# A change to a kernel

A Trainium2 kernel in raw Bass. Each change is traced through the code before it is run; then its result is given, and at the end why.

## The inputs

The reference program's inputs, by name, type and shape:

~~~text
x: float32 [32, 64, 256]
ctx_2048: float32 [32, 64, 256]
mask_BxS2_bk0: bool [32, 64]
g_xattn: float32 [2]
g_ffn: float32 [2]
L0_xattn_Wh: float32 [2, 128, 128]
L0_xattn_wg_w: float32 [256, 256]
L0_xattn_wo_w: float32 [256, 256]
L0_xattn_gn_gamma: float32 [256]
L0_xattn_gn_beta: float32 [256]
L0_ffn_gate_w: float32 [32, 256]
L0_ffn_bias_corr: float32 [32]
L0_ffn_up_w: float32 [32, 128, 256]
L0_ffn_down_w: float32 [32, 256, 128]
L0_ffn_shared_up_w: float32 [512, 256]
L0_ffn_shared_down_w: float32 [256, 512]
L1_ffn_w_gate: float32 [1024, 256]
L1_ffn_w_up: float32 [1024, 256]
L1_ffn_w_down: float32 [256, 1024]
L1_ffn_ln_weight: float32 [1024]
~~~

## The kernel

This version passes the check below. Parts that the changes do not touch are left out, as marked.

~~~python
from contextlib import ExitStack
import concourse.bass as bass
import numpy as np
from concourse import mybir
F32 = mybir.dt.float32
F16 = mybir.dt.float16
BF16 = mybir.dt.bfloat16
U32 = mybir.dt.uint32
I32 = mybir.dt.int32
U8 = mybir.dt.uint8
ALU = mybir.AluOpType
ACT = mybir.ActivationFunctionType
AX = mybir.AxisListType
P = 128
B, S, D = 32, 64, 256
# ... lines 16 to 18 left out
K = D // P
# ... lines 20 to 23 left out
I = 1024
NI = I // P
NG = E // 2
ROUTE_SCALE = 2.5
GN_EPS, LN_EPS, RMS_EPS, Q_EPS = 1e-3, 1e-5, 1e-6, 1e-5
ROUND = 1.5 * 2.0 ** 23
NEG = -1.6e31
# ... lines 31 to 37 stand in the diff
    def at(self, per=1, plus=0):
        if self.j is None:
            return self.c * per + plus
        assert self.c * per + plus >= 0
        return self.j * (2 * per) + (self.c * per + plus)
    def below(self, n):
        return self.j is None and self.c < n
def run_steps(eng, n, stages):
# ... lines 46 to 48 left out
    def step(t):
        for lag, stage in stages:
            if 0 <= t - lag < n:
                stage(Item(t - lag), (t - lag) % 2)
    for t in range(first):
        step(t)
    if turns:
        with eng.Fori(0, turns) as j:
            for k in range(2):
                for lag, stage in stages:
                    stage(Item(first + k - lag, j), (first + k - lag) % 2)
    for t in range(first + 2 * turns, n + top):
        step(t)
def slot_free(done, i, per=1):
    return [] if i.below(2) else [(done, i.at(per, -per))]
def free(done, i, per=1, plus=0):
    return [] if i.below(1) else [(done, i.at(per, plus))]
def landed(i, s):
    return i.at(8, 16 - 8 * s)
def landed_before(done, i, s):
    return [] if i.below(2) else [(done, i.at(8, -8 * s))]
def build(nc, a, out):
    with ExitStack() as ctx:
        def sb(name, shape, dt=F32):
            return ctx.enter_context(nc.sbuf_tensor(name, shape, dt))
        def sem(name):
            return ctx.enter_context(nc.semaphore(name))
        psum = ctx.enter_context(nc.psum_tensor("psum", [P, 8, 512], F32))
        xn_dram = nc.dram_tensor("xn_dram", (T, D), F32, kind="Internal").ap()
        ye_dram = nc.dram_tensor("ye_dram", (E * CAP, D), F32, kind="Internal").ap()
# ... lines 79 to 81 left out
        ones = sb("ones", [P, P], BF16)
        onesf = sb("onesf", [P, P])
        iota_c = sb("iota_c", [P, P], F16)
        iota_e = sb("iota_e", [P, E])
        tokid = sb("tokid", [P, NT])
# ... lines 87 to 92 stand in the diff
        wg = sb("wg", [P, K, D])
        wo = sb("wo", [P, K, D])
        gnp = sb("gnp", [P, 2, K])
        gateT = sb("gateT", [P, K, E])
        biasc = sb("biasc", [P, E])
        shup = sb("shup", [P, K, HS])
        shdn = sb("shdn", [P, NHS, D])
        upT = sb("upT", [P, E, K, P])
        dnT = sb("dnT", [P, E, D])
        gates = sb("gates", [P, 4])
        tg = sb("tg", [P, 4])
        q_w = sb("q_w", [P, 3, K * I], BF16)
# ... lines 105 to 110 stand in the diff
        ctx_all = sb("ctx_all", [P, NT, D])
        ctxT_all = sb("ctxT_all", [P, K, T])
        big = sb("big", [P, 2, NT * D])
        v_all = big[:, 0, :].rearrange("p (n d) -> p n d", n=NT)
        xhT_all = big[:, 1, :].rearrange("p (k t) -> p k t", k=K)
        gath = big[:, 0, :].rearrange("p (s r d) -> p s r d", s=2, r=8)
        wraw = big[:, :, :].rearrange("p a n -> p (a n)")[:, 2 * NT * D - 3 * K * I:].rearrange("p (w n) -> p w n", w=3)
# ... lines 118 to 122 left out
        mvx = sb("mvx", [P, 2, 2, 2])
        vex = sb("vex", [P, 2, 2])
        rsx = sb("rsx", [P, 2, 2])
        xn = sb("xn", [P, 2, 2, D])
        xnT = sb("xnT", [P, 2, K, 2 * P])
        zr = sb("zr", [P, 2, 2, D])
# ... lines 129 to 170 left out
        yr = rh[:, :, 0:2 * D].rearrange("p s (t d) -> p s t d", t=2)
        smx = sb("smx", [P, 2, 2])
        nmx = sb("nmx", [P, 2, 2])
        pexp = rh[:, 0, 0:4 * P].rearrange("p (s t m) -> p s t m", s=2, t=2)
        psumr = sb("psumr", [P, 2, 2])
        prec = sb("prec", [P, 2, 2])
        prt = sb("prt", [P, 2, 2])
# ... lines 178 to 185 stand in the diff
        xqT = rh[:, 0, 4 * P:8 * P].bitcast(BF16).rearrange("p (s k t) -> p s k t", s=2, k=K)
        upf = upT[:, :, :, :].rearrange("p e k h -> p (e k h)")
        sg = upf[:, 0:2048].rearrange("p (s i) -> p s i", s=2)
        hh = upf[:, 2048:4096].rearrange("p (s i) -> p s i", s=2)
        hw = upf[:, 4096:6144].rearrange("p (s i) -> p s i", s=2)
# ... lines 191 to 193 left out
        hq = dnf[:, 2048:4096].rearrange("p (s i) -> p s i", s=2)
        hqT = dnf[:, 0:1024].bitcast(BF16).rearrange("p (s i) -> p s i", s=2)
        mnegb = shup[0:2, :, :].rearrange("p k n -> p (k n)").bitcast(BF16).rearrange("p (n a m) -> p n a m", n=NT, a=2)
        sst = sb("sst", [P, 2, 1])
        msq = sb("msq", [P, 2, 1])
        rq = sb("rq", [P, 2, 1])
        ham = sb("ham", [P, 2, 1])
        hs1 = sb("hs1", [P, 2, 4])
        c_in = sem("consts_in")
        c_x = [sem(f"x_in{i}") for i in range(2)]
        c_cr = [sem(f"ctxT_ring_in{i}") for i in range(2)]
        c_ctx = sem("ctx_in")
        c_w2 = sem("phase2_weights_in")
# ... lines 207 to 214 stand in the diff
        st1, rs1, xh1 = sem("stats1"), sem("rstd1"), sem("normed1")
        t1, xhT1 = sem("transposed1"), sem("xhT_copied")
        pt1, ptc1 = sem("proj1"), sem("proj_copied")
        v1, vc1 = sem("values"), sem("values_copied")
        s1 = sem("scores1")
        am, at, bd = sem("a_matrix"), sem("a_transposed"), sem("a_blocks")
# ... lines 221 to 230 left out
        t3, xeT3, u3, hr3 = sem("xe_transposed"), sem("xeT_copied"), sem("h_ready"), sem("h_relu")
        ht3, h23, yd3, yc3 = sem("h_transposed"), sem("h_squared"), sem("ye_ready"), sem("ye_copied")
        yst = [sem(f"ye_stored{i}") for i in range(2)]
        gin = [[sem(f"rows_gathered{i}_{r}") for r in range(2)] for i in range(2)]
# ... lines 235 to 243 stand in the diff
        ost = [sem(f"out_stored{i}") for i in range(2)]
        wait_values = {e.engine: [e.alloc_register(f"wait_value{n}") for n in range(4)]
                       for e in (nc.scalar, nc.vector, nc.gpsimd)}
        def hold(eng, *waits):
            waits = [(s, v) for s, v in waits if not isinstance(v, int) or v > 0]
            if eng.engine in wait_values and any(not isinstance(v, int) for _, v in waits):
                regs = iter(wait_values[eng.engine])
                values = []
                for _, v in waits:
                    if not isinstance(v, int):
                        reg = next(regs)
                        eng.reg_mov(reg, v)
                        v = reg
                    values.append(v)
                eng.wait_ge(half_ok, 1)
                waits = [(s, v) for (s, _), v in zip(waits, values)]
            for s, v in waits:
                eng.wait_ge(s, v)
# ... lines 262 to 265 left out
        def xt(i, t):
            return x_all[:, bass.ds(i.at(2, t), 1), :].rearrange("p a d -> p (a d)")
        def bank(b, *shape):
            v = psum[:, b, :]
            if len(shape) == 2:
                return v.rearrange("p (a b) -> p a b", a=shape[0])
            return v
        block = ctx.enter_context(nc.Block())
        @block.sync
        def _(sp):
# ... lines 276 to 317 left out
            sp.dma_start(lnw, a["lnw"].to_broadcast([P, I])).then_inc(c_lnw, 16)
            ov = out.rearrange("(n p) d -> p n d", p=P)
            def store_out(i, s):
                hold(sp, (fo, i.at(2, 2)))
# ... lines 322 to 326 left out
        def _(pl):
            pl.memset(mhalf[:, :], -0.5).then_inc(half_ok, 1)
            pl.dma_start(gates[:, :], a["gates"].to_broadcast([P, 4])).then_inc(gates_in, 16)
            pl.dma_start(msk[:, :, :], a["mask"]).then_inc(mask_in, 16)
# ... lines 331 to 336 stand in the diff
            pl.memset(sel[:, :], 1.0).then_inc(half_ok, 1)
            pl.wait_ge(half_ok, 2)
            pl.affine_select(out=sel[:, :], in_=sel[:, :], compare_op=ALU.is_ge, fill=0.0, base=0,
                             pattern=[[1, P]], channel_multiplier=-S).then_inc(half_ok, 1)
# ... lines 341 to 343 left out
            def rstd(stats, val, mvb, veb, rsb, eps, done):
                def stage(i, s):
                    hold(pl, (stats, val(i)))
                    pl.tensor_scalar(veb[:, s, :], mvb[:, s, :, 1], eps, None, ALU.add).then_inc(done, 1)
                    hold(pl, (done, i.at(2, 1)))
                    pl.tensor_tensor(rsb[:, s, :], veb[:, s, :], mhalf[:, 0:2], ALU.pow).then_inc(done, 1)
                return stage
            run_steps(pl, NP, [(0, rstd(st1, lambda i: i.at(4, 4), mv, ve, rs, LN_EPS, rs1))])
            def square_shared(i, s):
                hold(pl, (rl2, i.at(1, 1)))
                pl.tensor_tensor(rh[:, s, :], rh[:, s, :], rh[:, s, :], ALU.mult).then_inc(sq2, 1)
            run_steps(pl, NP, [
                (0, rstd(sto, lambda i: i.at(4, 4), mv, ve, rs, GN_EPS, rso)),
                (2, square_shared),
                (1, rstd(x2, lambda i: i.at(5, 5), mvx, vex, rsx, LN_EPS, rs2))])
            pl.wait_ge(su2, NP)
            pl.wait_ge(mask_in, 16)
            for b in range(2):
                ins = pl.tensor_scalar(mnegb[:, :, b, :], msk8[:, :, :], -1.0, -NEG, ALU.add, ALU.mult)
            ins.then_inc(mk, 1)
            pl.wait_ge(mk, 1)
            pl.affine_select(out=mnegb, in_=mnegb, compare_op=ALU.is_equal, fill=NEG, base=0,
# ... lines 366 to 369 left out
            def gather_tokens(i, s):
                hold(pl, *slot_free(t3, i))
                pl.tensor_copy(tix[:, s, :], idxi[:, tiles(i)]).then_inc(tixs, 1)
                hold(pl, (tixs, i.at(1, 1)))
# ... lines 374 to 378 left out
            pl.wait_ge(wqs, 3 * NG)
            for s in range(2):
                pl.wait_ge(yst[s], 16 * NG // 2)
            def rows(part):
                def stage(i, s):
                    if part == 0:
                        hold(pl, *slot_free(c4, i, 12))
                        pl.tensor_copy(rix[:, s, :], dst_all[:, tiles(i), :].rearrange("p t k -> p (t k)"))\
                          .then_inc(rixs, 1)
                        hold(pl, (rixs, i.at(1, 1)))
                    for r in range(2 * part, 2 * part + 2):
                        pl.indirect_dma_start(
                            out=gath[:, s, r, :], out_offset=None, in_=ye_dram[:, :],
# ... lines 392 to 408 stand in the diff
                return act.activation(dst_ap, src, func, **kw).then_inc(done, 1)
            act.wait_ge(gates_in, 16)
            act.activation(tg[:, :], gates[:, :], ACT.Tanh).then_inc(tg_ok, 1)
            act.wait_ge(gram_ps, 1)
            act.activation(gram[:, :, :], bank(0)[:, 0:H * HD].rearrange("p (h e) -> p h e", h=H), ACT.Copy)\
               .then_inc(gram_sb, 1)
            def p1_v(i, s):
                hold(act, (v1, i.at(1, 1)))
                copy_to(v_all[:, tiles(i), :], bank(1, 2, D), vc1)
# ... lines 418 to 421 left out
            def affine(i, s):
                hold(act, (zt2, i.at(1, 1)), *slot_free(wy2, i))
# ... lines 424 to 427 left out
            def copy_xnT(i, s):
                hold(act, (t2, i.at(1, 1)), *slot_free(su2, i))
                copy_to(xnT[:, s, :, :], bank(2, K, 2 * P), xnT2)
            def tanh_logits(i, s):
                hold(act, (lg2, i.at(1, 1)), *free(ra, i, RA))
                copy_to(lgt[:, :], bank(5)[:, 0:2 * E], lt2, ACT.Tanh, scale=0.5)
            def relu_shared(i, s):
                hold(act, (su2, i.at(1, 1)), *slot_free(sd2, i))
# ... lines 436 to 438 left out
            def copy_xeT(i, s):
                hold(act, (t3, i.at(1, 1)), *slot_free(u3, i))
                copy_to(xeT[:, s, :, :], bank(2, K, 2 * P), xeT3)
            def square_h(i, s):
                hold(act, (ht3, i.at(1, 1)), *slot_free(yd3, i))
# ... lines 444 to 448 left out
            def copy_x2T(i, s):
                hold(act, (t4, i.at(1, 1)), *slot_free(sc4, i))
                copy_to(xnT[:, s, :, :], bank(4, K, 2 * P), xT4)
            def exps(i, s):
                hold(act, (mx4, i.at(2, 2)), *slot_free(pt4, i))
                for t in range(2):
                    ins = act.activation(pexp[:, s, t, :], bank(5)[:, t * P:(t + 1) * P], ACT.Exp, scale=SM_SCALE,
                                         bias=nmx[:, s, t:t + 1], accum_out=psumr[:, s, t:t + 1])
                ins.then_inc(ex4, 1)
            def copy_pT(i, s):
                hold(act, (pt4, i.at(1, 1)), *slot_free(ro4, i))
                copy_to(pT[:, s, :], bank(4)[:, 0:2 * P], pc4)
            def copy_xqT(i, s):
                hold(act, (t5, i.at(1, 1)), *slot_free(gu, i, 2))
                copy_to(xqT[:, s, :, :], bank(4, K, 2 * P), qT5, ACT.Identity, bias=mround[:, :])
            def silu(t):
                def stage(i, s):
                    hold(act, (gu, i.at(2, t + 1)), *free(hd, i, 2, t - 1))
                    act.activation(sg[:, t, :].rearrange("p (b n) -> p b n", b=2), psum[:, 0:2, :], ACT.Silu,
                                   scale=cgs[:, s, t:t + 1]).then_inc(sl, 1)
                return stage
# ... lines 470 to 476 stand in the diff
                def stage(i, s):
# ... lines 478 to 487 stand in the diff
                return pe.matmul(o, l, r, start=first, stop=last, skip_group_check=True)
            pe.wait_ge(half_ok, 4)
            pe.wait_ge(c_in, 16 * 4)
            for h in range(H):
# ... lines 492 to 495 left out
            def p1_v(i, s):
                n16 = landed(i, s)
                hold(pe, (c_cr[s], n16), *free(vc1, i))
                for t in range(2):
                    for h in range(H):
                        ins = mm_(bank(1, 2, D)[:, t, h * HD:(h + 1) * HD],
                                  cring[:, s, h, t * P:(t + 1) * P], wh[:, h, :])
                ins.then_inc(v1, 1)
            def p1_t(i, s):
                hold(pe, (xh1, i.at(2, 2)), *free(xhT1, i))
# ... lines 506 to 510 left out
            def p1_p(i, s):
                hold(pe, (xhT1, i.at(1, 1)), *free(ptc1, i))
# ... lines 513 to 528 left out
            def p2_o(i, s):
                hold(pe, *free(z2, i, 2))
                for h in range(H):
                    ins = mm_(bank(0, 2, D)[:, :, h * HD:(h + 1) * HD], bda[:, h, :],
                              v_all[:, tiles(i), h * HD:(h + 1) * HD])
                ins.then_inc(o2, 1)
            def p2_w(i, s):
                hold(pe, *free(wy2, i))
# ... lines 537 to 541 left out
            def p2_zt(i, s):
                hold(pe, (z2, i.at(2, 2)), *slot_free(xnT2, i))
# ... lines 544 to 548 left out
            def p2_y(i, s):
                hold(pe, (wy2, i.at(1, 1)), *slot_free(sa2, i))
                for t in range(2):
                    for k in range(K):
                        ins = mm_(bank(4, 2, D)[:, t, :], wyT[:, s, k, t * P:(t + 1) * P], wo[:, k, :],
# ... lines 554 to 563 left out
            def p2_lg(i, s):
                hold(pe, (xnT2, i.at(1, 1)), *free(lt2, i))
# ... lines 566 to 570 left out
            def p2_su(i, s):
                hold(pe, *free(rl2, i))
# ... lines 573 to 577 left out
            def p2_sd(i, s):
                last = i.j is None and i.c == NP - 1
                hold(pe, (sq2, i.at(1, 1)), (x2, i.at(5, 1 if last else 6)))
                for t in range(2):
                    for n in range(NHS):
                        ins = mm_(bank(4, 2, D)[:, t, :],
# ... lines 584 to 586 left out
            def p2_pos(i, s):
                hold(pe, (ra, i.at(RA, RA_MASK)), *free(rb, i, RB), *free(ia2, i))
# ... lines 589 to 594 left out
            def p2_ix(i, s):
                hold(pe, (rb, i.at(RB, RB)), *free(ia2, i))
# ... lines 597 to 605 left out
            def p3_t(i, s):
                n16 = landed(i, s)
                hold(pe, (xg[2 * s], n16), (xg[2 * s + 1], n16), *free(xeT3, i))
# ... lines 609 to 613 left out
            def p3_u(i, s):
                hold(pe, (xeT3, i.at(1, 1)), *free(hr3, i))
# ... lines 616 to 621 left out
            def p3_ht(i, s):
                hold(pe, (hr3, i.at(1, 1)), *free(h23, i))
# ... lines 624 to 626 left out
            def p3_d(i, s):
                hold(pe, (h23, i.at(1, 1)), *slot_free(yc3, i))
                for e in range(2):
                    w = dnT[:, bass.ds(i.at(2, e), 1), :]
                    ins = mm_(bank(s, 2, D)[:, e, :], h2T[:, s, 0, e * P:(e + 1) * P],
# ... lines 632 to 637 left out
            def x2t(i, s):
                hold(pe, (xn4, i.at(2, 2)), *free(qT5, i))
# ... lines 640 to 644 left out
            def score(i, s):
                hold(pe, (xT4, i.at(1, 1)), *free(ex4, i))
# ... lines 647 to 653 left out
                ins.then_inc(sc4, 1)
            def pt(i, s):
                hold(pe, (ex4, i.at(1, 1)), (xT4, i.at(1, 1)))
                for t in range(2):
# ... lines 658 to 670 stand in the diff
                                           xq[:, s, t, k * P:(k + 1) * P], ident[:, :])
                ins.then_inc(t5, 1)
            def gateup(t):
                def stage(i, s):
                    hold(pe, (qT5, i.at(1, 1)), *([] if i.below(1) and t == 0 else [(sl, i.at(2, t)), (hd, i.at(2, t))]),
                         *(free(fo, i, 2, -1) if t == 0 else []))
                    for w in range(2):
                        for b in range(2):
                            for k in range(K):
                                ins = mm_(psum[:, 2 * w + b, :], xqT[:, s, k, t * P:(t + 1) * P],
                                          q_w[:, w, k * I + b * 512:k * I + (b + 1) * 512], k == 0, k == K - 1)
                    ins.then_inc(gu, 1)
                return stage
            def hqt(t, b):
                def stage(i, s):
                    first = i.below(1) and t == 0 and b == 0
                    hold(pe, (hqd, i.at(2, t + 1)), *([] if first else [(hc, i.at(4, 2 * t + b))]))
                    for c in range(4):
                        ins = pe.transpose(bank(7)[:, c * P:(c + 1) * P],
                                           hq[:, t, (4 * b + c) * P:(4 * b + c + 1) * P], ident[:, :])
                    ins.then_inc(ht, 1)
                return stage
            def down(t):
                def stage(i, s):
                    last = i.j is None and i.c == NP - 1
                    hold(pe, (hc, i.at(4, 2 * t + 2)), (sl, i.at(2, 4 if t and not last else 2)),
                         *free(fo, i, 2, t - 1))
                    for c in range(NI):
                        ins = mm_(bank(t)[:, 0:D], hqT[:, t, c * P:(c + 1) * P],
                                  q_w[:, 2, c * D:(c + 1) * D], c == 0, c == NI - 1)
                    ins.then_inc(dwn, 1)
                return stage
            pe.wait_ge(c_ctx, 32)
            pe.wait_ge(mk, 2)
            pe.wait_ge(wqs, 3 * NG)
# ... lines 706 to 709 left out
        def _(dve):
            class Chain:
                def __init__(self, s_, i, per):
                    self.s, self.i, self.per, self.n = s_, i, per, 0
# ... lines 714 to 728 stand in the diff
                n16 = landed(i, s)
                hold(dve, (c_x[s], n16))
                c = Chain(st1, i, 4)
                stats(c, lambda t: xt(i, t), s, bn, mv)
                c.end()
            def normalise(rsem, src, s, i, mvb, rsb, done, dest, *waits):
                hold(dve, (rsem, i.at(2, 2)), *waits)
                for t in range(2):
                    dve.tensor_scalar(dest[:, s, t, :], src(t), mvb[:, s, t, 0:1], rsb[:, s, t:t + 1],
                                      ALU.subtract, ALU.mult).then_inc(done, 1)
            def xtile(i):
                return lambda t: xt(i, t)
            def p1_norm(i, s):
                normalise(rs1, xtile(i), s, i, mv, rs, xh1, xn, (st1, i.at(4, 4)), *slot_free(t1, i))
            def p1_pt(i, s):
                hold(dve, (pt1, i.at(1, 1)), *slot_free(s1, i))
# ... lines 745 to 747 left out
            dve.tensor_tensor(amat[:, :, 0:S], bank(3)[0:S, 0:H * S].rearrange("p (h t) -> p h t", h=H),
                              dn[:, :, :], ALU.mult).then_inc(am, 1)
            dve.wait_ge(am, 1)
            dve.scalar_tensor_tensor(amat[:, :, S:2 * S], amat[:, :, 0:S], -1.0, amat[:, :, 0:S],
                                     ALU.mult, ALU.max).then_inc(am, 1)
# ... lines 753 to 762 left out
            def o_stats(i, s):
                hold(dve, (o2, i.at(1, 1)))
                c = Chain(sto, i, 4)
                stats(c, lambda t: bank(0, 2, D)[:, t, :], s, bn, mv)
                c.end()
            def z(i, s):
                normalise(rso, lambda t: bank(0, 2, D)[:, t, :], s, i, mv, rs, z2, zr, (sto, i.at(4, 4)), *slot_free(zt2, i))
            def wy(i, s):
                hold(dve, (aff, i.at(1, 1)), (w2, i.at(1, 1)), *slot_free(y2, i))
                dve.scalar_tensor_tensor(wyT[:, s, :, :], bank(3, K, 2 * P), 0.0, tr[:, s, :, :],
                                         ALU.max, ALU.mult).then_inc(wy2, 1)
            def x1(i, s):
                hold(dve, (y2, i.at(1, 1)))
                c = Chain(x2, i, 5)
                c(dve.scalar_tensor_tensor(x_all[:, tiles(i), :], bank(4, 2, D), tg[:, 0:1], x_all[:, tiles(i), :],
                                           ALU.mult, ALU.add))
                c.sync()
                stats(c, xtile(i), s, bnx, mvx)
                c.end()
            def xn_(i, s):
                st = landed_before(xnst[s], i, s)
                normalise(rs2, xtile(i), s, i, mvx, rsx, xn2, xn, (x2, i.at(5, 5)), *slot_free(t2, i), *st)
            def shared(i, s):
                hold(dve, (sd2, i.at(1, 1)))
                dve.scalar_tensor_tensor(x_all[:, tiles(i), :], bank(4, 2, D), tg[:, 2:3], x_all[:, tiles(i), :],
                                         ALU.mult, ALU.add).then_inc(sa2, 1)
            def route_a(i, s):
                hold(dve, (lt2, i.at(1, 1)))
                c = Chain(ra, i, RA)
                c(dve.tensor_scalar(sig[:, :, :], lgt[:, :].rearrange("p (t e) -> p t e", t=2), 0.5, 0.5,
                                    ALU.mult, ALU.add))
                c.sync()
                c(dve.tensor_tensor(sc[:, :, :], sig[:, :, :], biasc[:, None, :].to_broadcast([P, 2, E]), ALU.add))
                c.sync()
                v = sc[:, :, :].rearrange("p t (g m) -> p (t g) m", g=G)
                c(dve.tensor_tensor(psm[:, :, 0:2], v[:, :, 0:4:2], v[:, :, 1:4:2], ALU.add))
                c(dve.tensor_tensor(psm[:, :, 2:4], v[:, :, 0:2], v[:, :, 2:4], ALU.add))
                c(dve.tensor_tensor(psm[:, :, 4:5], v[:, :, 0:1], v[:, :, 3:4], ALU.add))
                c(dve.tensor_tensor(psm[:, :, 5:6], v[:, :, 1:2], v[:, :, 2:3], ALU.add))
# ... lines 802 to 815 left out
                c(dve.tensor_reduce(gm[:, :], eqg[:, :, :, :].rearrange("p t g k -> p (t g) k"), AX.X, ALU.add))
                c.sync()
                c(dve.tensor_tensor(msc[:, :, :].rearrange("p t (g m) -> p (t g) m", g=G), v,
                                    gm[:, :, None].to_broadcast([P, 2 * G, E // G]), ALU.mult))
# ... lines 820 to 831 left out
                with nc.allow_low_precision(reason="sums of at most one 1"):
                    c(dve.tensor_reduce(mm[:, :, :], oh[:, :, :, :].rearrange("p t k e -> p t e k"), AX.X, ALU.add))
                assert c.n == RA_MASK, c.n
                c(dve.tensor_tensor(wsel[:, :, :, :], oh[:, :, :, :],
                                    sig[:, :, None, :].to_broadcast([P, 2, TOPK, E]), ALU.mult))
                c.sync()
                c(dve.tensor_reduce(w4[:, :, :], wsel[:, :, :, :], AX.X, ALU.add))
                c.sync()
                c(dve.tensor_reduce(wden[:, :, 0], w4[:, :, :], AX.X, ALU.add))
                c.sync()
                c(dve.tensor_scalar(wden[:, :, :], wden[:, :, :], 1e-20, None, ALU.add))
                c.sync()
                c(dve.reciprocal(wrec[:, :, :], wden[:, :, :]))
                c.sync()
                c(dve.tensor_tensor(wn[:, :, :], w4[:, :, :], wrec[:, :, :].to_broadcast([P, 2, TOPK]), ALU.mult))
                c.sync()
                c(dve.tensor_scalar(wn[:, :, :], wn[:, :, :], tg[:, 2:3], ROUTE_SCALE, ALU.mult, ALU.mult))
                c.end()
            def route_b(i, s):
                hold(dve, (pos2, i.at(1, 1)), (ra, i.at(RA, RA)), *free(ix2, i))
                c = Chain(rb, i, RB)
                pos = bank(1)[:, 0:2 * E].rearrange("p (t e) -> p t e", t=2)
                c(dve.tensor_tensor(wsel[:, :, :, :], oh[:, :, :, :],
                                    pos[:, :, None, :].to_broadcast([P, 2, TOPK, E]), ALU.mult))
                c(dve.tensor_tensor(mcum[:, :], mcum[:, :], mm[:, 0, :], ALU.add))
                c.sync()
                c(dve.tensor_tensor(mcum[:, :], mcum[:, :], mm[:, 1, :], ALU.add))
                c(dve.tensor_reduce(posk[:, :, :], wsel[:, :, :, :], AX.X, ALU.add))
# ... lines 860 to 863 left out
                c(dve.tensor_tensor(wk_all[:, tiles(i), :], wn[:, :, :], vald[:, :, :], ALU.mult))
                c(dve.scalar_tensor_tensor(dst_all[:, tiles(i), :], eif[:, :, :], float(CAP), dst[:, :, :],
                                           ALU.mult, ALU.add))
                c(dve.tensor_tensor(te[:, :, :], oh[:, :, :, :].rearrange("p t k e -> p t (k e)"),
                                    tokid[:, tiles(i), None].to_broadcast([P, 2, TOPK * E]), ALU.mult))
# ... lines 869 to 872 left out
            def add_slots(i, s):
                hold(dve, (ix2, i.at(1, 1)), *free(ia2, i))
                dve.tensor_tensor(idxf[:, :], bank(1)[:, 2 * E:3 * E], idxf[:, :], ALU.add).then_inc(ia2, 1)
            dve.wait_ge(c_w2, 16 * 11)
            dve.wait_ge(tg_ok, 1)
# ... lines 878 to 881 left out
            def relu_h(i, s):
                hold(dve, (u3, i.at(1, 1)), *slot_free(ht3, i))
                dve.tensor_scalar(hr[:, s, 0, :], bank(3)[:, 0:2 * P], 0.0, None, ALU.max).then_inc(hr3, 1)
            def copy_y(i, s):
                st = landed_before(yst[s], i, s)
                hold(dve, (yd3, i.at(1, 1)), *st)
                dve.tensor_copy(yr[:, s, :, :], bank(s, 2, D)).then_inc(yc3, 1)
            dve.wait_ge(wq_s, 1)
# ... lines 890 to 896 stand in the diff
                v = wraw[:, :, cols]
                c = Chain(wqs, i, 3)
                c(dve.tensor_tensor(v, v, winv[:, :, None].to_broadcast([P, 3, n]), ALU.mult))
                c.sync()
                c(dve.tensor_scalar(v, v, ROUND, ROUND + 1.0, ALU.add, ALU.min))
                c.sync()
                c(dve.tensor_scalar(q_w[:, :, cols], v, ROUND - 1.0, ROUND, ALU.max, ALU.subtract))
                c.end()
            run_steps(dve, NG, [(1, relu_h), (0, ternary), (2, copy_y)])
            def combine(i, s):
                c = Chain(c4, i, 12)
# ... lines 908 to 960 stand in the diff
                    dve.scalar_tensor_tensor(hh[:, t, :].rearrange("p (b n) -> p b n", b=2), psum[:, 2:4, :],
                                             cus[:, s, t:t + 1], sg[:, t, :].rearrange("p (b n) -> p b n", b=2),
                                             ALU.mult, ALU.mult).then_inc(hd, 1)
                return stage
            def hw_(t):
                def stage(i, s):
                    hold(dve, (hd, i.at(2, t + 1)))
                    dve.tensor_tensor(hw[:, t, :], hh[:, t, :], lnw[:, :], ALU.mult).then_inc(hwd, 1)
                    hold(dve, (hwd, i.at(4, 2 * t + 1)))
                    dve.tensor_reduce(ham[:, t, :], hw[:, t, :], AX.X, ALU.max, apply_absolute_value=True)\
                       .then_inc(hwd, 1)
# ... lines 972 to 1002 stand in the diff
    expo = idx[None, :] - idx[:, None]
    d = np.where(expo[None] <= 0, gam[:, None, None] ** np.minimum(expo, 0)[None], np.float32(0)).astype(np.float32)
    d = d / np.sqrt(d.sum(axis=-1))[:, None, :]
    return np.ascontiguousarray((d / np.sqrt(np.float32(HD))).astype(np.float32).transpose(1, 0, 2))
def kernel(**inputs):
# ... lines 1008 to 1013 left out
    def blocks(w, rows=P):
        return cont(w.reshape(-1, rows, w.shape[-1]).transpose(1, 0, 2))
    feeds = {
        "x": cont(v["x"].reshape(T, D)),
        "ctx": cont(v["ctx_2048"].reshape(T, D)),
        "ctxT": cont(v["ctx_2048"].reshape(T, D).T),
# ... lines 1020 to 1033 left out
        "w_gate": blocks(cont(v["L1_ffn_w_gate"].T)).reshape(P, K * I),
        "w_up": blocks(cont(v["L1_ffn_w_up"].T)).reshape(P, K * I),
        "w_down": blocks(cont(v["L1_ffn_w_down"].T)).reshape(P, K * I),
# ... lines 1037 to 1049 left out
    out = nc.dram_tensor("out_0_dram", (T, D), F32, kind="ExternalOutput").ap()
    build(nc, aps, out)
    r = _run(nc, [arrays], core_ids=[0])
    return r.results[0]["out_0_dram"].reshape(B, S, D)
~~~

## The check

Each version is built for the chip and then run in the instruction-level simulator with its race detector on. The run must end, and the outputs must be finite and agree with the reference within bounds. A version can fail by a data race, a semaphore race, a deadlock, NaN or inf, wrong values, a read of memory that it has not written, or a refusal by the build. The simulator fills memory that was never written with NaN and refuses most reads of bytes that still belong to an earlier tile.

## Change 1, to the kernel above

~~~diff
--- before.py
+++ after.py
@@ -31,7 +31,6 @@
 SM_SCALE = 1.0 / 16.0
 RA, RA_MASK = 29, 22
 RB = 17
-QQ = 9
 class Item:
     def __init__(self, c, j=None):
         self.c, self.j, self.slot = c, j, c % 2
@@ -87,6 +86,7 @@
         sel = sb("sel", [2, P], BF16)
         mhalf = sb("mhalf", [P, 4])
         mround = sb("mround", [P, 1])
+        mone = sb("mone", [P, 2])
         wh = sb("wh", [P, H, HD])
         whT = sb("whT", [P, H, HD])
         gram = sb("gram", [P, H, HD])
@@ -105,6 +105,8 @@
         wabs = sb("wabs", [P, 4])
         wmean = sb("wmean", [P, 3])
         winv = sb("winv", [P, 3])
+        wdown = sb("wdown", [P, 1])
+        table = sb("table", [P, 1])
         msk = sb("msk", [2, NT, S // 4], I32)
         msk8 = msk[:, :, :].bitcast(U8)
         x_all = sb("x_all", [P, NT, D])
@@ -178,8 +180,8 @@
         pT = rh[:, 1, 0:4 * P].rearrange("p (s m) -> p s m", s=2)
         x3n = zr
         amx = sb("amx", [P, 2, 2])
+        qc = sb("qc", [P, 2, 2])
         qs = sb("qs", [P, 2, 2])
-        dq = sb("dq", [P, 2, 2])
         cgs = sb("cgs", [P, 2, 2])
         cus = sb("cus", [P, 2, 2])
         xq = tr
@@ -207,8 +209,9 @@
         c_w3 = sem("expert_weights_in")
         c_w4 = sem("ffn_weights_in")
         c_lnw = sem("ln_weight_in")
-        tixs, rixs, wqs, fsc = sem("token_index"), sem("row_index"), sem("ternary_steps"), sem("final_scale")
-        hqs = [sem(f"h_quant_steps{t}") for t in range(2)]
+        tixs, rixs, wqs = sem("token_index"), sem("row_index"), sem("ternary_steps")
+        hss = [sem(f"h_scale_steps{t}") for t in range(2)]
+        rws, xsc, tbl = sem("read_weight"), sem("x_scale_steps"), sem("table_loads")
         half_ok = sem("half_ok")
         gates_in, tg_ok = sem("gates_in"), sem("tanh_of_gates")
         gram_ps, gram_sb = sem("gram_ps"), sem("gram_sb")
@@ -235,9 +238,9 @@
         c4, rs4, xn4 = sem("combined"), sem("x2_rstd"), sem("x2_normed")
         t4, xT4, sc4, mx4, ex4 = sem("x2_transposed"), sem("x2T_copied"), sem("scores4"), sem("scores_max"), sem("exp_done")
         pt4, pc4, ro4, x34 = sem("p_transposed"), sem("pT_copied"), sem("read_out"), sem("x3_stats")
-        rs5, q5, t5, qT5 = sem("x3_rstd"), sem("x3_quant"), sem("xq_transposed"), sem("xqT_copied")
+        rs5, qa5, q5, t5, qT5 = sem("x3_rstd"), sem("x3_absmax"), sem("x3_quant"), sem("xq_transposed"), sem("xqT_copied")
         gu, sl, hd, ssd = sem("gate_up"), sem("silu_done"), sem("h_done"), sem("h_sumsq")
-        hwd, ms, rr, hqd = sem("hw_done"), sem("mean_square"), sem("h_rstd"), sem("h_quant")
+        hwd, hqd = sem("hw_done"), sem("h_quant")
         ht, hc, dwn, fo = sem("hq_transposed"), sem("hqT_copied"), sem("down_ready"), sem("x4_ready")
         wq_a, wq_s, wq_r, wq_g = sem("w_abs"), sem("w_total"), sem("w_scale"), sem("w_quant")
         mask_in, mk = sem("mask_in"), sem("mask_ready")
@@ -331,6 +334,7 @@
             pl.memset(ones[:, :], 1.0)
             pl.memset(onesf[:, :], 1.0)
             pl.memset(mround[:, :], -ROUND)
+            pl.memset(mone[:, :], -1.0)
             pl.memset(mcum[:, :], 0.0)
             pl.memset(idxf[:, :], 0.0)
             pl.memset(bda[:, :, :], 0.0)
@@ -392,17 +396,43 @@
                             in_offset=bass.IndirectOffsetOnAxis(ap=rix[:, s, r:r + 1], axis=0),
                             bounds_check=E * CAP - 1, oob_is_err=False).then_inc(gin[s][r // TOPK], 16)
                 return stage
-            def rms(t):
-                def stage(i, s):
-                    hold(pl, (ssd, i.at(2, t + 1)), *free(hqd, i, 2, t - 1))
-                    pl.tensor_scalar(msq[:, t, :], sst[:, t, :], 1.0 / I, RMS_EPS, ALU.mult, ALU.add).then_inc(ms, 1)
-                    hold(pl, (ms, i.at(2, t + 1)))
-                    pl.tensor_tensor(rq[:, t, :], msq[:, t, :], mhalf[:, 0:1], ALU.pow).then_inc(rr, 1)
-                return stage
+            def read_weight(i, s):
+                hold(pl, (ex4, i.at(1, 1)))
+                pl.tensor_scalar(prt[:, s, :], smx[:, s, :], NEG / 2, tg[:, 1:2], ALU.is_gt, ALU.mult).then_inc(rws, 1)
+                pl.tensor_tensor(prec[:, s, :], psumr[:, s, :], mone[:, :], ALU.pow).then_inc(rws, 1)
+                hold(pl, (rws, i.at(3, 2)))
+                pl.tensor_tensor(prt[:, s, :], prt[:, s, :], prec[:, s, :], ALU.mult).then_inc(rws, 1)
+            def x_scale(i, s):
+                hold(pl, (qa5, i.at(3, 3)), *slot_free(hd, i, 2))
+                pl.tensor_scalar(qc[:, s, :], amx[:, s, :], Q_EPS, 1.0 / 127.0, ALU.max, ALU.mult).then_inc(xsc, 1)
+                hold(pl, (xsc, i.at(4, 1)))
+                pl.tensor_tensor(qs[:, s, :], qc[:, s, :], mone[:, :], ALU.pow).then_inc(xsc, 1)
+                pl.tensor_scalar(cgs[:, s, :], qc[:, s, :], wmean[:, 0:1], None, ALU.mult).then_inc(xsc, 1)
+                pl.tensor_scalar(cus[:, s, :], qc[:, s, :], wmean[:, 1:2], None, ALU.mult).then_inc(xsc, 1)
+            def h_scale(t):
+                def stage(i, s):
+                    def step(n):
+                        hold(pl, (hss[t], i.at(6, n)))
+                    hold(pl, (ssd, i.at(2, t + 1)), (hwd, i.at(4, 2 * t + 2)), *free(fo, i, 2, t - 1))
+                    pl.tensor_scalar(msq[:, t, :], sst[:, t, :], 1.0 / I, RMS_EPS, ALU.mult, ALU.add)\
+                      .then_inc(hss[t], 1)
+                    step(1)
+                    pl.tensor_tensor(rq[:, t, :], msq[:, t, :], mhalf[:, 0:1], ALU.pow).then_inc(hss[t], 1)
+                    step(2)
+                    pl.tensor_scalar(hs1[:, t, 0:1], ham[:, t, :], rq[:, t, :], Q_EPS, ALU.mult, ALU.max)\
+                      .then_inc(hss[t], 1)
+                    step(3)
+                    pl.tensor_tensor(hs1[:, t, 1:2], hs1[:, t, 0:1], mone[:, 0:1], ALU.pow).then_inc(hss[t], 1)
+                    step(4)
+                    pl.tensor_scalar(hs1[:, t, 2:3], hs1[:, t, 1:2], rq[:, t, :], 127.0, ALU.mult, ALU.mult).then_inc(hss[t], 1)
+                    pl.tensor_tensor(hs1[:, t, 3:4], hs1[:, t, 0:1], wdown[:, :], ALU.mult).then_inc(hss[t], 1)
+                return stage
+            pl.wait_ge(wq_r, 3)
+            pl.wait_ge(tg_ok, 1)
             run_steps(pl, NP, [
                 (0, rows(0)), (0, rows(1)), (1, rstd(c4, lambda i: i.at(12, 12), mv, ve, rs, LN_EPS, rs4)),
-                (0, rows(2)), (0, rows(3)), (2, rms(0)), (2, rms(1)),
-                (1, rstd(x34, lambda i: i.at(9, 9), mvx, vex, rsx, LN_EPS, rs5))])
+                (0, rows(2)), (0, rows(3)), (2, h_scale(0)), (1, read_weight), (2, h_scale(1)),
+                (1, rstd(x34, lambda i: i.at(6, 6), mvx, vex, rsx, LN_EPS, rs5)), (1, x_scale)])
         @block.scalar
         def _(act):
             def copy_to(dst_ap, src, done, func=ACT.Copy, **kw):
@@ -470,7 +500,7 @@
             def sumsq(t):
                 def stage(i, s):
                     hold(act, (hd, i.at(2, t + 1)), *([] if i.below(1) and t == 0 else [(ssd, i.at(2, t))]),
-                         *free(ms, i, 2, t - 1))
+                         *free(hss[t], i, 6, -5))
                     act.activation(sqj, hh[:, t, :], ACT.Square, accum_out=sst[:, t, :]).then_inc(ssd, 1)
                 return stage
             def copy_hqT(t, b):
@@ -478,10 +508,16 @@
                     hold(act, (ht, i.at(4, 2 * t + b + 1)), *free(dwn, i, 2, t - 1))
                     copy_to(hqT[:, t, b * 512:(b + 1) * 512], bank(7), hc, ACT.Identity, bias=mround[:, :])
                 return stage
+            def load_table(func, n):
+                def stage(i, s):
+                    if not (i.below(1) and n == 0):
+                        hold(act, (tbl, i.at(2, n)))
+                    act.activation(table[:, :], mround[:, :], func).then_inc(tbl, 1)
+                return stage
             run_steps(act, NP, [
-                (1, copy_xqT), (1, silu(0)), (1, sumsq(0)), (0, copy_x2T), (1, silu(1)), (0, exps),
-                (2, copy_hqT(1, 0)), (2, copy_hqT(1, 1)), (1, sumsq(1)), (0, copy_pT), (1, copy_hqT(0, 0)),
-                (1, copy_hqT(0, 1))])
+                (1, copy_xqT), (1, silu(0)), (1, sumsq(0)), (0, copy_x2T), (1, silu(1)), (1, load_table(ACT.Exp, 0)),
+                (0, exps), (2, copy_hqT(1, 0)), (2, copy_hqT(1, 1)), (1, sumsq(1)), (0, copy_pT),
+                (1, copy_hqT(0, 0)), (1, copy_hqT(0, 1)), (1, load_table(ACT.Silu, 1))])
         @block.tensor
         def _(pe):
             def mm_(o, l, r, first=True, last=True):
@@ -658,13 +694,13 @@
                     ins = pe.transpose(bank(4)[:, t * P:(t + 1) * P], pexp[:, s, t, :], ident[:, :])
                 ins.then_inc(pt4, 1)
             def read(i, s):
-                hold(pe, (pc4, i.at(1, 1)), *free(x34, i, 9, -4))
+                hold(pe, (pc4, i.at(1, 1)), *free(x34, i, 6, -4))
                 for t in range(2):
                     ins = mm_(bank(6, 2, D)[:, t, :], pT[:, s, t * P:(t + 1) * P],
                               ctx_all[:, bass.ds(i.at(2, t), 1), :].rearrange("p a d -> p (a d)"))
                 ins.then_inc(ro4, 1)
             def xqt(i, s):
-                hold(pe, (q5, i.at(QQ, QQ)), (pc4, i.at(1, 1)))
+                hold(pe, (q5, i.at(2, 2)), (pc4, i.at(1, 1)))
                 for t in range(2):
                     for k in range(K):
                         ins = pe.transpose(bank(4, K, 2 * P)[:, k, t * P:(t + 1) * P],
@@ -714,15 +750,15 @@
                 def __call__(self, ins):
                     self.n += 1
                     return ins.then_inc(self.s, 1)
-                def sync(self):
-                    hold(dve, (self.s, self.i.at(self.per, self.n)))
+                def sync(self, but=0):
+                    hold(dve, (self.s, self.i.at(self.per, self.n - but)))
                 def end(self):
                     assert self.n == self.per, (self.n, self.per)
             def stats(c, src, s, bnb, mvb):
                 for t in range(2):
                     c(dve.bn_stats(bnb[:, s, t, :], src(t)))
-                c.sync()
-                for t in range(2):
+                for t in range(2):
+                    c.sync(1 - t)
                     c(dve.bn_aggr(mvb[:, s, t, :], bnb[:, s, t, :]))
             dve.wait_ge(half_ok, 1)
             def p1_stats(i, s):
@@ -890,7 +926,8 @@
             dve.tensor_scalar(wmean[:, :], bank(6)[:, 0:3], 1.0 / (I * D), Q_EPS, ALU.mult, ALU.max).then_inc(wq_r, 1)
             dve.wait_ge(wq_r, 1)
             dve.reciprocal(winv[:, :], wmean[:, :]).then_inc(wq_r, 1)
-            dve.wait_ge(wq_r, 2)
+            dve.tensor_scalar(wdown[:, :], wmean[:, 2:3], 1.0 / 127.0, tg[:, 3:4], ALU.mult, ALU.mult).then_inc(wq_r, 1)
+            dve.wait_ge(wq_r, 3)
             def ternary(i, s):
                 n = K * I // NG
                 cols = bass.ds(i.at(n), n)
@@ -908,53 +945,45 @@
                 hold(dve, *[(gin[s][t], i.at(8 * TOPK, 16 * TOPK - 8 * TOPK * s)) for t in range(2)])
                 for k in range(TOPK):
                     for t in range(2):
+                        if k > 0:
+                            c.sync(1)
                         w = wk_all[:, bass.ds(i.at(2, t), 1), k:k + 1].rearrange("p a b -> p (a b)")
                         c(dve.scalar_tensor_tensor(xt(i, t), gath[:, s, t * TOPK + k, :], w, xt(i, t),
                                                    ALU.mult, ALU.add))
-                    c.sync()
+                c.sync()
                 stats(c, xtile(i), s, bn, mv)
                 c.end()
             def x2n(i, s):
                 normalise(rs4, xtile(i), s, i, mv, rs, xn4, xn, (c4, i.at(12, 12)), *slot_free(t4, i))
             def smax(i, s):
-                hold(dve, (sc4, i.at(1, 1)), *slot_free(x34, i, 9))
+                hold(dve, (sc4, i.at(1, 1)), *slot_free(x34, i, 6))
                 dve.tensor_reduce(smx[:, s, :], bank(5)[:, 0:2 * P].rearrange("p (t m) -> p t m", t=2), AX.X, ALU.max)\
                    .then_inc(mx4, 1)
                 hold(dve, (mx4, i.at(2, 1)))
                 dve.tensor_scalar(nmx[:, s, :], smx[:, s, :], -SM_SCALE, None, ALU.mult).then_inc(mx4, 1)
             def x3(i, s):
-                hold(dve, (ex4, i.at(1, 1)))
-                c = Chain(x34, i, 9)
-                c(dve.tensor_scalar(prt[:, s, :], smx[:, s, :], NEG / 2, None, ALU.is_gt))
-                c(dve.reciprocal(prec[:, s, :], psumr[:, s, :]))
-                c.sync()
-                c(dve.scalar_tensor_tensor(prt[:, s, :], prt[:, s, :], tg[:, 1:2], prec[:, s, :], ALU.mult, ALU.mult))
-                c.sync()
-                hold(dve, (ro4, i.at(1, 1)))
+                hold(dve, (rws, i.at(3, 3)), (ro4, i.at(1, 1)))
+                c = Chain(x34, i, 6)
                 for t in range(2):
                     c(dve.scalar_tensor_tensor(xt(i, t), bank(6, 2, D)[:, t, :], prt[:, s, t:t + 1], xt(i, t),
                                                ALU.mult, ALU.add))
                 c.sync()
                 stats(c, xtile(i), s, bnx, mvx)
                 c.end()
-            def quant(i, s):
-                hold(dve, (rs5, i.at(2, 2)), (x34, i.at(9, 9)), *slot_free(t5, i), *slot_free(hd, i, 2))
-                c = Chain(q5, i, QQ)
+            def x3_absmax(i, s):
+                hold(dve, (rs5, i.at(2, 2)), (x34, i.at(6, 6)))
+                c = Chain(qa5, i, 3)
                 for t in range(2):
                     c(dve.tensor_scalar(x3n[:, s, t, :], xt(i, t), mvx[:, s, t, 0:1], rsx[:, s, t:t + 1],
                                         ALU.subtract, ALU.mult))
                 c.sync()
                 c(dve.tensor_reduce(amx[:, s, :], x3n[:, s, :, :], AX.X, ALU.max, apply_absolute_value=True))
-                c.sync()
-                c(dve.tensor_scalar(dq[:, s, :], amx[:, s, :], Q_EPS, 1.0 / 127.0, ALU.max, ALU.mult))
-                c.sync()
-                c(dve.reciprocal(qs[:, s, :], dq[:, s, :]))
-                c(dve.tensor_scalar(cgs[:, s, :], dq[:, s, :], wmean[:, 0:1], None, ALU.mult))
-                c(dve.tensor_scalar(cus[:, s, :], dq[:, s, :], wmean[:, 1:2], None, ALU.mult))
-                c.sync()
-                for t in range(2):
-                    c(dve.tensor_scalar(xq[:, s, t, :], x3n[:, s, t, :], qs[:, s, t:t + 1], ROUND, ALU.mult, ALU.add))
                 c.end()
+            def x3_quant(i, s):
+                hold(dve, (xsc, i.at(4, 4)), *slot_free(t5, i))
+                for t in range(2):
+                    dve.tensor_scalar(xq[:, s, t, :], x3n[:, s, t, :], qs[:, s, t:t + 1], ROUND, ALU.mult, ALU.add)\
+                       .then_inc(q5, 1)
             def h_(t):
                 def stage(i, s):
                     hold(dve, (sl, i.at(2, t + 1)), *free(ssd, i, 2, t - 1))
@@ -972,31 +1001,20 @@
                 return stage
             def hquant(t):
                 def stage(i, s):
-                    hold(dve, (rr, i.at(2, t + 1)), (hwd, i.at(4, 2 * t + 2)), *free(ht, i, 4, 2 * t - 2))
-                    dve.tensor_scalar(hs1[:, t, 0:1], ham[:, t, :], rq[:, t, :], Q_EPS, ALU.mult, ALU.max)\
-                       .then_inc(hqs[t], 1)
-                    hold(dve, (hqs[t], i.at(4, 1)))
-                    dve.tensor_scalar(hs1[:, t, 1:2], hs1[:, t, 0:1], 1.0 / 127.0, None, ALU.mult).then_inc(hqs[t], 1)
-                    hold(dve, (hqs[t], i.at(4, 2)))
-                    dve.reciprocal(hs1[:, t, 2:3], hs1[:, t, 1:2]).then_inc(hqs[t], 1)
-                    hold(dve, (hqs[t], i.at(4, 3)))
-                    dve.tensor_scalar(hs1[:, t, 3:4], hs1[:, t, 2:3], rq[:, t, :], None, ALU.mult).then_inc(hqs[t], 1)
-                    hold(dve, (hqs[t], i.at(4, 4)))
-                    dve.tensor_scalar(hq[:, t, :], hw[:, t, :], hs1[:, t, 3:4], ROUND, ALU.mult, ALU.add)\
+                    hold(dve, (hss[t], i.at(6, 6)), *free(ht, i, 4, 2 * t - 2))
+                    dve.tensor_scalar(hq[:, t, :], hw[:, t, :], hs1[:, t, 2:3], ROUND, ALU.mult, ALU.add)\
                        .then_inc(hqd, 1)
                 return stage
             def final(t):
                 def stage(i, s):
-                    dve.tensor_scalar(hs1[:, t, 0:1], hs1[:, t, 1:2], wmean[:, 2:3], tg[:, 3:4], ALU.mult, ALU.mult)\
-                       .then_inc(fsc, 1)
-                    hold(dve, (dwn, i.at(2, t + 1)), (fsc, i.at(2, t + 1)))
-                    dve.scalar_tensor_tensor(xt(i, t), bank(t)[:, 0:D], hs1[:, t, 0:1], xt(i, t),
+                    hold(dve, (dwn, i.at(2, t + 1)))
+                    dve.scalar_tensor_tensor(xt(i, t), bank(t)[:, 0:D], hs1[:, t, 3:4], xt(i, t),
                                              ALU.mult, ALU.add).then_inc(fo, 1)
                 return stage
             dve.wait_ge(c_lnw, 16)
             run_steps(dve, NP, [
                 (2, final(0)), (0, combine), (1, h_(0)), (0, x2n), (1, hw_(0)), (2, hquant(1)), (0, smax),
-                (1, h_(1)), (1, hw_(1)), (1, hquant(0)), (0, x3), (2, final(1)), (0, quant)])
+                (1, h_(1)), (1, hw_(1)), (0, x3), (1, hquant(0)), (0, x3_absmax), (2, final(1)), (0, x3_quant)])
 def decay_masks():
     gam = (1.0 - 2.0 ** (-5.0 - np.arange(H, dtype=np.float32))).astype(np.float32)
     idx = np.arange(S, dtype=np.float32)
~~~

### Trace

1. The hunks, in order.
- `QQ` goes. Added: `mone` [P,2], `wdown` [P,1], `table` [P,1]; `dq` becomes `qc`.
- Semaphores: `fsc`, `hqs`, `ms`, `rr` go; `hss[2]`, `rws`, `xsc`, `tbl`, `qa5` come.
- Pool: memset of `mone`; `rms` is replaced by `read_weight`, `x_scale`, `h_scale(t)`; new waits `wq_r` 3 and `tg_ok` 1; new stage list; x34 counts 6 per item.
- ACT: `sumsq` waits on `hss[t]`; `load_table` is added twice per step.
- PE: `read` uses x34 per 6, `xqt` uses q5 per 2.
- DVE: `Chain.sync(but)`, `stats` with staggered syncs, `wdown`, `combine` with `sync(1)`, shorter `x3`, `quant` split into `x3_absmax` and `x3_quant`, `hquant` cut to one instruction, `final` reads `hs1[:, t, 3:4]`, stage order changed.

2. Removed names. `QQ`'s printed uses are in `Chain(q5, i, QQ)` and `xqt`; both changed. `dq`, `fsc`, `hqs`, `ms` and `rr` have no use left in the printed lines. The new SBUF is 4 words per partition, while `dq` to `qc` is equal in size, so growth is 16 bytes before padding and needs no sum.

3. `mone` is written by the Pool memset, which stands before later `half_ok` steps. It is read only by Pool in the final phase, after many waits such as `wqs` 3*NG that descend from PE work behind `half_ok` 4. Memory is written before its read.

4. `wdown`: `wq_r` counts 1 (wmean), then `reciprocal` and `wdown` bring it to 3. `wdown` needs `wmean` (wait 1) and `tg` (the DVE's earlier `tg_ok` wait). Ternary waits 3, Pool waits 3. Both increments come from one engine and only the full sum is awaited, so no partial count is ambiguous.

5. `stats` with `but`: in `c4`, `combine` issues 8 accumulations, bn_stats gives 10, then `sync(1)` waits for 9, which covers bn_stats of t=0; bn_aggr makes 11, `sync(0)` waits for 11, which covers bn_stats of t=1; the last makes 12. Total 12 agrees with `Chain(c4, i, 12)`. Does a wait for n-1 identify the right instruction? The DVE queue is strict FIFO by the Trainium skill's VectorE and TensorE pages, and increments come at completion of one in-order pipe, so the first n-1 increments are those of the first n-1 instructions. In `combine`, k=1, t=0 waits for 1 of 2: the t=0 write of k=0. Then k=1, t=1 waits for 2. Each xt tile is thus ordered against its own prior write.

6. `x3`: 2 updates, 2 bn_stats, 2 bn_aggr make 6. `free(x34, i, 6, -4)` in `read` for item 1 gives 2: both reads of bank 6 in item 0 are complete. That agrees with the two first increments of the chain.

7. `read_weight`: two independent writes count 2, the third waits at 3i+2 and makes 3. Overwriting `prt[:, s]` of item i-2 needs `x3(i-2)` finished: it waits ex4(i), whose exps need mx4(i), whose `smax` waits `slot_free(x34, i, 6)`. Ordered through that chain. No PSUM operand appears in any new Pool instruction: `smx`, `psumr`, `amx`, `sst`, `ham` are all SBUF.

8. `sumsq(t)` waits `free(hss[t], i, 6, -5)`: for item 1 that is 1, the msq read of `sst` in item 0. Correct target. `load_table`: item 0 Exp runs unheld, Silu waits 1, item 1 Exp waits 2, Silu waits 3; each write of `table` follows the former. Exp and Silu of a large negative number give a finite value near zero, and nothing reads `table`.

9. `h_scale(t)` increments: msq 1, rq 2, hs1[0] 3, hs1[1] 4, hs1[2] and hs1[3] to 6. `hquant(t)` waits 6i+6. `final(t)` reads `hs1[:, t, 3:4]`, and the rewrite is guarded by `free(fo, i, 2, t - 1)`. For t=0, item i: fo >= 2i-1, that is `final(0)` of item i-1. For t=1: fo >= 2i, that is `final(1)` of item i-1. The data is guarded, but does the place of `final(1)` in the DVE list allow this wait to be met in time?

10. Write the two queues. DVE step 2 (lag 0 is item 2, lag 1 is item 1, lag 2 is item 0):
final(0) of 0, combine 2, h_(0) 1, x2n 2, hw_(0) 1, hquant(1) 0, smax 2, h_(1) 1, hw_(1) 1, x3 2, hquant(0) 1, x3_absmax 2, final(1) of 0, x3_quant 2.
Pool step 3 (lag 0 is item 3, lag 1 is item 2, lag 2 is item 1):
rows(0), rows(1) 3, rstd(c4) 2, rows(2), rows(3) 3, h_scale(0) 1, read_weight 2, h_scale(1) 1, rstd(x34) 2, x_scale 2.

11. Values. At DVE step 2 `final(0)` of item 0 brings `fo` to 1. No other stage increments `fo`; the next increment is `final(1)` of item 0, later in that step.
`x3_absmax` of item 2 holds on `(rs5, i.at(2, 2))` = 6. `rs5` gains 2 per item from Pool's `rstd(x34, ...)`; items 0 and 1 give 4, so it needs item 2, in Pool step 3.
Ahead of it on Pool stands `h_scale(1)` of item 1, holding on `free(fo, i, 2, t - 1)` with t=1: `below(1)` is false for c=1, so the wait is fo >= 2.
Pool waits for fo 2. DVE gives it by `final(1)` of item 0, which stands behind `x3_absmax` of item 2. That waits for rs5 6, which stands behind Pool's wait. A closed ring.

12. Could an earlier trip save it? Item 0 has `i.below(1)` true, so Pool step 2 (h_scale(1) of item 0, rstd(x34) of item 1) passes, and DVE step 1 passes. The first step with the ring is DVE 2 against Pool 3. The unseen lines 46 to 48 choose only how many steps are unrolled; in the loop the same list order and the same `at` arithmetic hold, so the ring stays. Item 2 exists, with T/128 = 16 tiles in pairs, NP 8.

13. Did the old form have it? `rms(1)` waited `free(hqd, i, 2, 0)`, met by `hquant(1)` of item 0, which stood before `smax` in the DVE list. The wait has moved from hqd to fo, while `final(1)` stayed late. The ring is new.

14. Can engine waits overtake? Each engine's stream issues in program order, and a `wait_ge` blocks what follows on it. The ring is independent of timing.

15. Remaining places. `x_scale` holds `slot_free(hd, i, 2)`, so cgs/cus/qs of item i-2 have been consumed. `x3_quant` waits xsc 4i+4 and `slot_free(t5, i)`, which frees xq. No fault appears there. The PE order list is left out, but the ring does not involve it.

16. Weighing: the one fault is certain on every schedule: DVE at `x3_absmax` of item 2 and Pool at `h_scale(1)` of item 1 wait on each other. The earlier phases show no fault that would be met first. The forecast is a deadlock in the last phase.

Verdict before the run: it deadlocks (chance of passing: 3 in 100).

### Result

The version deadlocked.

~~~text
DeadlockException: Deadlock detected!
simulate(): machine quiescent with 13 timeline(s) still parked — deadlock:
  Core 0: DVE waits for PL, PL waits for DVE.
  The program has branches, so an instruction said to be still to come may never run.
  Core 0: DVE is stuck at I-4923 (EventSemaphore, just before kernel.py:977): x3_rstd (Sem195) is 4 and must be >= 6. PL I-724 (TensorScalarPtr, kernel.py:351) would add 1, but comes 6 instructions after I-713, where PL is stuck; 7 more instructions would add to it.
  Core 0: PL is stuck at I-713 (TensorScalarPtr, kernel.py:417): x4_ready (Sem209) is 1 and must be >= 2. DVE I-4929 (TensorScalarPtr, kernel.py:1011) would add 1, but comes 4 instructions after I-4923, where DVE is stuck; 10 m
~~~

## Trying a fix

Step 11 found this ring: x3_rstd is 4 of 6 for DVE at `x3_absmax` of item 2, and x4_ready is 1 of 2 for PL at `h_scale(1)` of item 1. The repair must put `final(1)` before `x3_absmax`; the cut line adds nothing needed.

~~~diff
--- before.py
+++ after.py
@@ -1015,5 +1015,5 @@
             run_steps(dve, NP, [
                 (2, final(0)), (0, combine), (1, h_(0)), (0, x2n), (1, hw_(0)), (2, hquant(1)), (0, smax),
-                (1, h_(1)), (1, hw_(1)), (0, x3), (1, hquant(0)), (0, x3_absmax), (2, final(1)), (0, x3_quant)])
+                (1, h_(1)), (1, hw_(1)), (0, x3), (1, hquant(0)), (2, final(1)), (0, x3_absmax), (0, x3_quant)])
 def decay_masks():
     gam = (1.0 - 2.0 ** (-5.0 - np.arange(H, dtype=np.float32))).astype(np.float32)
~~~

`final(1)` of item 0 now brings `fo` to 2 before `x3_absmax` waits, so Pool reaches the third `rs5` pair. No count or byte changes. Since `x3` of item 2 had passed, `hc` 4 and `sl` 4 were already met for `down(1)`; its place in the left-out PE list is the risk, but the passing version also had `final(1)` before `quant`. A race hidden by the early stop remains possible. Chance of passing: 88 in 100.

The patched version passed the check.

The pass bears out that `final(1)` behind `x3_absmax` closed the ring; the patched version was not run on a chip. That the repair "must" move `final(1)` is too strong: the code shows another place to open the ring, on Pool's side. The patch cures the ring and keeps the split and the `fo` guard. `x3_absmax` now stands behind the wait for `down(1)` of two items earlier. Moving Pool's x34 `rstd` stage ahead of `h_scale(1)` would likely also do, untried and resting partly on the left-out PE list.

## Why change 1 failed

A wait holds everything behind it on its engine, by the code and the message. Before the change `rms(1)` waited on `hqd`, met by `hquant(1)` earlier in the DVE list, and the wait on `rs5` sat in `quant`, after `final(1)`. A chip would be harmed: the Trainium skill's page on debugging hangs lists an unsatisfiable set of semaphore waits as a cause (not run).

The trace in hindsight. Steps 10 to 12 decided it and hold.

Step 5 names the "VectorE and TensorE pages" for strict FIFO; the statement stands on the TensorE and PSUM pages.

Step 13 is incomplete: "The wait has moved from hqd to fo, while `final(1)` stayed late" omits that the wait on `rs5` formerly stood behind `final(1)`, in `quant`. The split put it in front.

Step 3 leaned on left-out Pool and PE lines. The patched version's pass supports the closures of steps 5 to 9 in the simulator.

To carry over. When a change moves a wait to a later semaphore or splits a stage, write out the stage lists of all engines on the path for the first item past the `below` exemption, and check that each increment waited for stands ahead of every wait that depends on the waiter.
